# A change to a kernel

A Trainium2 kernel in raw Bass. Each change is traced through the code before it is run; then its result is given, and at the end why.

## The inputs

From the reference program:

~~~python
kernel_name = 'mk_macaron_d1_jaxref_r4_1d1b89'
~~~

The reference program's inputs, by name, type and shape:

~~~text
L0_attn_x: float32 [4, 1024, 256]
L0_attn_Wq: float32 [256, 256]
L0_attn_Wk: float32 [256, 256]
L0_attn_Wv: float32 [256, 256]
L0_attn_Wa: float32 [256, 512]
L0_attn_Wg: float32 [256, 256]
L0_attn_Wo: float32 [256, 256]
L0_attn_ln1_scale: float32 [256]
L0_attn_ln1_bias: float32 [256]
L0_attn_W1: float32 [256, 1024]
L0_attn_b1: float32 [1024]
L0_attn_W2: float32 [1024, 256]
L0_attn_b2: float32 [256]
L0_attn_ln2_scale: float32 [256]
L0_attn_ln2_bias: float32 [256]
L0_ffn_gate_w: float32 [256, 8]
L0_ffn_gate_b: float32 [8]
L0_ffn_w1: float32 [8, 256, 1024]
L0_ffn_b1: float32 [8, 1024]
L0_ffn_w2: float32 [8, 1024, 256]
L0_ffn_b2: float32 [8, 256]
~~~

## The kernel

This version passes the check below. Parts that the changes do not touch are left out, as marked.

~~~python
from contextlib import ExitStack
import concourse.bass as bass
from concourse import mybir
F32 = mybir.dt.float32
F32R = mybir.dt.float32r
BF16 = mybir.dt.bfloat16
I32 = mybir.dt.int32
ALU = mybir.AluOpType
ACT = mybir.ActivationFunctionType
AX = mybir.AxisListType.X
P = 128
BATCH, SEQ, D, F = 4, 1024, 256, 1024
N = BATCH * SEQ
NE, CAP = 8, 160
SLOTS = NE * CAP
KD, KF = D // P, F // P
NT = N // P
BT = 512
JT = BT // P
NB = N // BT
XB = 2
RB = 4
ST = SLOTS // P
GE = 4
NG = NE // GE
# ... lines 26 to 28 left out
QW = QT * P
# ... lines 30 to 38 left out
class Chain:
    def __init__(self, eng, sem):
        self.eng, self.sem, self.base, self.n = eng, sem, 0, 0
    def step(self, ins):
        ins.then_inc(self.sem, 1)
        self.n += 1
        return self.n
    def after(self, n=None):
        n = self.n if n is None else n
        self.eng.wait_ge(self.sem, self.base + n)
    def link(self, ins):
        self.step(ins)
        self.after()
# ... lines 52 to 71 left out
def norm_rows(nc, out, x, mean, rstd):
    return nc.vector.tensor_scalar(out, x, mean, rstd, ALU.subtract, ALU.mult)
def macaron_kernel(nc, x, wq, wk, wv, wa, wg, wo, ln1_s, ln1_b, w1, b1, w2, b2, ln2_s, ln2_b,
                   gate_w, gate_b, ew1, eb1, ew2, eb2, out):
    x_mid = nc.dram_tensor("x_mid", [N, D], F32, kind="Internal").ap()
    z_mid = nc.dram_tensor("z_mid", [N, D], F32, kind="Internal").ap()
# ... lines 78 to 80 left out
    with ctx:
        def sb(name, shape, dt, c=ctx):
            return c.enter_context(nc.sbuf_tensor(name, shape, dt))
        cst = dict(
            ident=sb("ident", [P, P], F32), ident_r=sb("ident_r", [P, P], F32R),
            iota_p=sb("iota_p", [P, P], F32),
            before=sb("before", [P, P], F32),
            ones=sb("ones", [P, P], F32),
            desc=sb("desc", [P, NE], F32),
            first_slot=sb("first_slot", [P, NE], F32),
# ... lines 91 to 93 left out
            not_first=sb("not_first", [P, NE, NT], F32),
            gate_w=sb("gate_w_sb", [P, KD, NE], F32), gate_b=sb("gate_b_sb", [P, NE], F32),
            eb=sb("eb", [NE * KF, P], F32), eb2r=sb("eb2r", [NE * KD, P], F32),
            b1t=sb("b1t", [P, NE * KF], F32), b2t=sb("b2t", [P, NE * KD], F32),
            eps_in=sb("eps_in", [P, ST], F32), eps_ln=sb("eps_ln", [P, ST], F32),
            minus_half=sb("minus_half", [P, ST], F32),
            logits=sb("logits", [P, NT, NE], F32),
# ... lines 101 to 109 left out
        bank = [ctx.enter_context(nc.psum_tensor(f"bank{k}", [P, 512], F32)) for k in range(8)]
        expert_half_step(nc, 0, xf, x_mid, xf, bank, cst, ring0, gate_w, gate_b, ew1, eb1, ew2, eb2, dense,
                         dense_src)
        attention(nc, x_mid, z_mid, outf, bank, cst, dense, b1, b2, ln1_s, ln1_b, ln2_s, ln2_b)
        expert_half_step(nc, 1, outf, outf, None, bank, cst, ring0, gate_w, gate_b, ew1, eb1, ew2, eb2, None,
                         None)
def expert_half_step(nc, turn, src, dst, copy_from, bank, cst, ring0, gate_w, gate_b, ew1, eb1, ew2, eb2,
                     dense, dense_src):
    first = turn == 0
    with ExitStack() as ctx:
        sems = ctx.enter_context(Semaphores(nc))
        def sb(name, shape, dt):
            return ctx.enter_context(nc.sbuf_tensor(f"{name}_{turn}", shape, dt))
# ... lines 123 to 134 left out
        r8 = [scratch[:, k * NT * NE:(k + 1) * NT * NE].rearrange("p (t e) -> p t e", e=NE) for k in range(3)]
        mask = sb("mask", [P, NT, NE], F32)
        tot = sb("tot", [P, NE, NT], F32)
        run = sb("run", [P, NE, NT], F32)
# ... lines 139 to 141 left out
        hot_a = scratch[:, 3 * NT * NE:3 * NT * NE + NT * ST].rearrange("p (t a) -> p t a", a=ST)
# ... lines 143 to 146 left out
        st = sb("st", [P, ST, 6], F32)
        mv = sb("mv", [P, ST, 2], F32)
        spare = sb("spare_v", [P, 1], F32)
        rs = sb("rs", [P, ST], F32)
        if first:
            xc = [sb(f"xc{k}", [P, JT, D], F32) for k in range(RB)]
            xt = [hid[:, k].rearrange("p m n -> p (m n)")[:, 0:KD * BT].rearrange("p (k n) -> p k n", k=KD)
# ... lines 154 to 156 left out
        x_in = [sem(f"x_in{k}") for k in range(RB)]
        copied = sem("copied")
        w_in = [sem(f"w_in{k}") for k in range(GE)]
        raw_in = [sem(f"raw_in{k}") for k in range(RB)]
# ... lines 161 to 163 left out
        gps = sem("gps")
        var_ready, rstd_ready, xn_ready = sem("var_ready"), sem("rstd_ready"), sem("xn_ready")
        tp_ready, xt_ready, lg_ready, lg_done = sem("tp_ready"), sem("xt_ready"), sem("lg_ready"), sem("lg_done")
# ... lines 167 to 178 left out
        def slots(e):
            return slice(e % GE * CAP, (e % GE + 1) * CAP)
        def tiles_done(e):
            return (e + 1) * CAP // P
        def expert_steps():
# ... lines 184 to 186 left out
            for e in range(1, NE):
# ... lines 188 to 195 left out
            yield "down", NE - 1
            for a in range(tiles_done(NE - 3), ST):
# ... lines 198 to 203 left out
        def raw_pieces():
            hi, lo = dense["w_in_h"], dense["w_in_l"]
            wa, wk, wv, wg, wq, wo, w1, w2 = dense_src
            for half in range(2):
                c = slice(half * D, (half + 1) * D)
                yield wa[:, c].rearrange("(k p) n -> p k n", p=P), hi[:, :, c], lo[:, :, c]
            for at, w in ((KK, wk), (VV, wv), (GG, wg), (QQ, wq)):
                c = slice(at * D, (at + 1) * D)
                yield w.rearrange("(k p) n -> p k n", p=P), hi[:, :, c], lo[:, :, c]
            yield wo.rearrange("(k p) n -> p k n", p=P), dense["wo_h"][:], dense["wo_l"][:]
            for part in range(2):
                c = slice(part * F // 2, (part + 1) * F // 2)
                yield w1[:, c].rearrange("(k p) n -> p k n", p=P), dense["w1_h"][:, :, c], dense["w1_l"][:, :, c]
            for part in range(2):
                c = slice(part * KF // 2, (part + 1) * KF // 2)
                yield (w2[part * F // 2:(part + 1) * F // 2, :].rearrange("(k p) n -> p k n", p=P),
                       dense["w2_h"][:, c, :], dense["w2_l"][:, c, :])
        pieces = list(raw_pieces()) if first else []
        def raw_view(n):
            shape = pieces[n][1].shape
            return xc[n % RB][:].rearrange("p a b -> p (a b)")[:, 0:shape[1] * shape[2]].rearrange(
                "p (k n) -> p k n", k=shape[1])
        @block.sync
        def _(sp):
            if first:
                sp.dma_start(cst["gate_w"][:], gate_w.rearrange("(k p) e -> p k e", p=P)).then_inc(gp_in, 16)
# ... lines 230 to 242 stand in the diff
                    sp.wait_ge(down_ready, KD * (e - GE + 1))
                sp.dma_start(w1_of(s), ew1[e].rearrange("(k p) f -> p k f", p=P)).then_inc(w_in[s], 16)
                sp.dma_start(w2_of(s), ew2[e].rearrange("(m p) d -> p m d", p=P)).then_inc(w_in[s], 16)
                if first and e == GE - 1:
                    sp.wait_ge(tp_ready, NB * KD)
                    for n, (piece, _, _) in enumerate(pieces):
                        if n >= RB:
                            sp.wait_ge(raw_done, n + 1 - RB)
                        sp.dma_start(raw_view(n), piece).then_inc(raw_in[n % RB], 16)
                        if n == RB - 1:
                            sp.dma_start(dst, copy_from).then_inc(copied, 16)
        @block.gpsimd
        def _(pool):
            own = Chain(pool, gps)
            if first:
                def put(t, pattern, base=0, rows=0):
                    own.step(nc.gpsimd.iota(t, pattern=pattern, base=base, channel_multiplier=rows,
                                            allow_small_or_imprecise_dtypes=True))
                own.step(nc.gpsimd.memset(cst["ident"][:], 0.0))
                own.step(nc.gpsimd.memset(cst["before"][:], 1.0))
                own.step(nc.gpsimd.memset(cst["ones"][:], 1.0))
                own.step(nc.gpsimd.memset(cst["not_first"][:], 1.0))
                own.step(nc.gpsimd.memset(cst["eps_in"][:], LN_EPS_IN))
                own.step(nc.gpsimd.memset(cst["eps_ln"][:], LN_EPS))
                own.step(nc.gpsimd.memset(cst["minus_half"][:], -0.5))
                put(cst["iota_p"][:], [[1, P]])
                put(cst["desc"][:], [[-1, NE]], base=NE)
                put(cst["first_slot"][:], [[CAP, NE]])
                put(cst["tile_no"][:], [[1, ST]])
                put(cst["tok_t"][:], [[1, NT]], base=1)
                put(cst["tok_p"][:], [[0, 1]], rows=1)
                own.after()
                own.step(nc.gpsimd.affine_select(out=cst["ident"][:], in_=cst["ident"][:], compare_op=ALU.not_equal,
                                                 fill=1.0, base=0, pattern=[[-1, P]], channel_multiplier=1))
                own.step(nc.gpsimd.affine_select(out=cst["before"][:], in_=cst["before"][:], compare_op=ALU.is_gt,
                                                 fill=0.0, base=0, pattern=[[1, P]], channel_multiplier=-1))
# ... lines 279 to 295 stand in the diff
                    nc.gpsimd.indirect_dma_start(
                        out=xg[:, a, :], out_offset=None, in_=src,
                        in_offset=bass.IndirectOffsetOnAxis(ap=idx_g[:, a:a + 1], axis=0)).then_inc(xg_in[a], 16)
            def gathered_rstd(half):
                c = slice(half * GT, (half + 1) * GT)
                pool.wait_ge(gvar_ready, half + 1)
                own.link(nc.gpsimd.tensor_tensor(rs[:, c], mv[:, c, 1], cst["eps_in"][:, c], ALU.add))
                nc.gpsimd.tensor_tensor(rs[:, c], rs[:, c], cst["minus_half"][:, c], ALU.pow).then_inc(grstd_ready, 1)
            gather(range(0, GT + 2))
            gathered_rstd(0)
            gather(range(GT + 2, ST))
            gathered_rstd(1)
            if first:
                pool.wait_ge(copied, 16)
            for a in range(ST):
                pool.wait_ge(xo_ready, a + 1)
                nc.gpsimd.indirect_dma_start(
                    out=dst, out_offset=bass.IndirectOffsetOnAxis(ap=idx_s[:, a:a + 1], axis=0),
                    in_=xo[:, a % GT, :], in_offset=None, bounds_check=N - 1,
                    oob_is_err=False).then_inc(scattered[a % GT], 16)
            for k in range(GT):
                pool.wait_ge(scattered[k], 16 * NG)
        @block.vector
        def _(v):
            own = Chain(v, dve)
            V = nc.vector
            if first:
                v.wait_ge(made, 1)
                own.link(V.tensor_copy(cst["ident_r"][:], cst["ident"][:]))
# ... lines 325 to 372 stand in the diff
                return t[:].unsqueeze(2).to_broadcast([P, NT, NE])
            def small(c):
                return cst[c][:].unsqueeze(1).to_broadcast([P, NT, NE])
            top, total, prob, best, kept, slot, tile_f, row_f = r1
            own.link(V.reduce_max(top[:], lg, AX))
            V.tensor_tensor(r8[0], lg, wide(top), ALU.subtract).then_inc(shifted, 1)
            v.wait_ge(shifted, 1)
            own.link(V.tensor_scalar(r8[1], r8[0], 0.0, None, ALU.is_equal))
            own.link(V.tensor_tensor(r8[1], r8[1], small("desc"), ALU.mult))
            own.link(V.reduce_max(best[:], r8[1], AX))
            V.tensor_tensor(mask[:], r8[1], wide(best), ALU.is_equal).then_inc(mask_ready, 1)
            v.wait_ge(exped, 1)
            own.link(V.reduce_sum(total[:], r8[2], AX))
            own.link(V.reciprocal(prob[:], total[:]))
            v.wait_ge(count_ready, 1)
            pre = bank[3][:, 0:NT * NE].rearrange("p (t e) -> p t e", e=NE)
            own.link(V.tensor_copy(tot[:], bank[3][:, NT * NE:2 * NT * NE].rearrange("p (t e) -> p e t", e=NE)))
            own.link(V.tensor_tensor_scan(run[:].rearrange("p e t -> p (e t)"),
                                          cst["not_first"][:].rearrange("p e t -> p (e t)"),
                                          tot[:].rearrange("p e t -> p (e t)"), 0.0, ALU.mult, ALU.add))
            own.link(V.tensor_tensor(run[:], run[:], tot[:], ALU.subtract))
            own.link(V.tensor_tensor(r8[0], pre, run[:].rearrange("p e t -> p t e"), ALU.add))
            own.link(V.scalar_tensor_tensor(r8[1], r8[0], float(CAP), mask[:], ALU.is_lt, ALU.mult))
            own.link(V.reduce_sum(kept[:], r8[1], AX))
            own.link(V.tensor_tensor(r8[0], r8[0], small("first_slot"), ALU.add))
            own.link(V.tensor_tensor(r8[0], r8[0], r8[1], ALU.mult))
            own.link(V.reduce_sum(slot[:], r8[0], AX))
            own.link(V.tensor_copy(r1i[0][:], slot[:]))
            own.link(V.tensor_scalar(r1i[1][:], r1i[0][:], 7, None, ALU.logical_shift_right))
            own.link(V.tensor_copy(tile_f[:], r1i[1][:]))
            own.link(V.scalar_tensor_tensor(row_f[:], tile_f[:], -float(P), slot[:], ALU.mult, ALU.add))
            own.link(V.tensor_tensor(hot_a, cst["tile_no"][:].unsqueeze(1).to_broadcast([P, NT, ST]),
                                     tile_f[:].unsqueeze(2).to_broadcast([P, NT, ST]), ALU.is_equal))
            own.link(V.tensor_tensor(hot_a, hot_a, kept[:].unsqueeze(2).to_broadcast([P, NT, ST]), ALU.mult))
            own.link(V.tensor_copy(gpart[0][:], prob[:]))
            own.link(V.tensor_tensor(prob[:], prob[:], gpart[0][:], ALU.subtract))
            own.link(V.tensor_copy(gpart[1][:], prob[:]))
            own.link(V.tensor_tensor(gpart[2][:], prob[:], gpart[1][:], ALU.subtract))
            own.step(V.tensor_tensor(val[:, :, 0, :], hot_a,
                                     cst["tok_t"][:].unsqueeze(2).to_broadcast([P, NT, ST]), ALU.mult))
            own.step(V.tensor_scalar(val[:, :, 1, :], hot_a, cst["tok_p"][:, 0:1], None, ALU.mult))
            for k in range(3):
                own.step(V.tensor_tensor(val[:, :, 2 + k, :], hot_a,
                                         gpart[k][:].unsqueeze(2).to_broadcast([P, NT, ST]), ALU.mult))
            V.tensor_tensor(hot[:], cst["iota_p"][:].unsqueeze(1).to_broadcast([P, NT, P]),
                            row_f[:].unsqueeze(2).to_broadcast([P, NT, P]), ALU.is_equal).then_inc(hot_ready, 1)
            v.wait_ge(list_ready, 1)
            own.link(V.tensor_copy(lst[:], bank[3][:, 0:5 * ST].rearrange("p (v a) -> p v a", a=ST)))
            own.link(V.scalar_tensor_tensor(ids[0][:], lst[:, 0, :], float(P), lst[:, 1, :], ALU.mult, ALU.add))
            own.step(V.tensor_scalar(ids[1][:], ids[0][:], float(P), 0.0, ALU.subtract, ALU.max))
            own.link(V.tensor_scalar(ids[2][:], ids[0][:], 0.0, BIG, ALU.is_equal, ALU.mult))
            own.step(V.scalar_tensor_tensor(ids[0][:], ids[0][:], float(P), ids[2][:], ALU.subtract, ALU.add))
            V.tensor_copy(idx_g[:], ids[1][:]).then_inc(idx_ready, 1)
            own.link(V.tensor_tensor(gate[:], lst[:, 2, :], lst[:, 3, :], ALU.add))
            own.step(V.tensor_copy(idx_s[:], ids[0][:]))
            own.link(V.tensor_tensor(gate[:], gate[:], lst[:, 4, :], ALU.add))
            own.link(V.tensor_scalar(gate[:], gate[:], 0.5, None, ALU.mult))
            for half in range(2):
                tiles = range(half * GT, (half + 1) * GT)
                for a in tiles:
                    v.wait_ge(xg_in[a], 16)
                    own.step(V.bn_stats(st[:, a, :], xg[:, a, :]))
                own.after()
                for a in tiles:
                    ins = V.bn_aggr(mv[:, a, :], st[:, a, :])
# ... lines 438 to 442 left out
                for a in tiles:
                    if a >= XB:
                        v.wait_ge(gtp_ready, a - XB + 1)
                    norm_rows(nc, xn[:, a % XB, :], xg[:, a, :], mv[:, a, 0:1],
                              rs[:, a:a + 1]).then_inc(gxn_ready, 1)
            for n, (_, hi, lo) in enumerate(pieces):
                v.wait_ge(raw_in[n % RB], 16 * (n // RB + 1))
                V.tensor_copy(hi, raw_view(n)).then_inc(raw_hi, 1)
                v.wait_ge(raw_hi, n + 1)
                V.tensor_tensor(lo, raw_view(n), hi.bitcast(F32), ALU.subtract).then_inc(raw_done, 1)
            for a in range(ST):
                v.wait_ge(otp_ready, a + 1)
                if a >= GT:
                    v.wait_ge(scattered[a % GT], 16)
                V.scalar_tensor_tensor(xo[:, a % GT, :], bank[6 + a % 2][:, 0:D], gate[:, a:a + 1], xg[:, a, :],
                                       ALU.mult, ALU.add).then_inc(xo_ready, 1)
        @block.scalar
# ... lines 460 to 470 stand in the diff
                act.wait_ge(gtp_ready, a + 1)
                S.activation(xdt[:, :, a * P:(a + 1) * P],
                             bank[6 + a % 2][:, 0:KD * P].rearrange("p (k n) -> p k n", k=KD),
                             ACT.Copy).then_inc(xdt_ready, 1)
            def up(e):
                for m in range(KF):
                    b = m % 4
                    act.wait_ge(up_ready[b], 2 * e + m // 4 + 1)
                    S.activation(hid[:, e % 2, m, :], bank[b][:, 0:CAP], ACT.Gelu_apprx_tanh,
                                 bias=cst["b1t"][:, e * KF + m:e * KF + m + 1]).then_inc(gelu_done[b], 1)
            def down(e):
                if e >= GE:
                    act.wait_ge(otp_ready, -(-(e - GE + 1) * CAP // P))
                for d in range(KD):
                    act.wait_ge(down_ready, e * KD + d + 1)
                    S.activation(eot[:, d, slots(e)], bank[4 + d][:, 0:CAP], ACT.Identity,
                                 bias=cst["b2t"][:, e * KD + d:e * KD + d + 1]).then_inc(eo_done, 1)
            do = dict(turn_in=turn_in, up=up, down=down)
            for name, n in expert_steps():
                if name in do:
                    do[name](n)
        @block.tensor
        def _(pe):
            T = nc.tensor
            ident = cst["ident"]
            if first:
                pe.wait_ge(made, 1)
                pe.wait_ge(gp_in, 64)
                T.transpose(bank[4][:, 0:NE * KF], cst["eb"][:], ident[0:NE * KF, 0:NE * KF])
# ... lines 500 to 524 stand in the diff
            T.matmul(bank[3][:, NT * NE:2 * NT * NE], cst["ones"][:], m2, start=True, stop=True).then_inc(count_ready, 1)
            pe.wait_ge(hot_ready, 1)
            for t in range(NT):
                ins = T.matmul(bank[3][:, 0:5 * ST], hot[:, t, :], val[:, t, :, :].rearrange("p v a -> p (v a)"),
                               start=t == 0, stop=t == NT - 1)
            ins.then_inc(list_ready, 1)
            def turn_in(a):
                pe.wait_ge(gxn_ready, a + 1)
                if a >= 2:
                    pe.wait_ge(xdt_ready, a - 1)
                for d in range(KD):
                    ins = T.transpose(bank[6 + a % 2][:, d * P:(d + 1) * P], xn[:, a % XB, d * P:(d + 1) * P],
                                      ident[:])
                ins.then_inc(gtp_ready, 1)
            def up(e):
                s = e % GE
                pe.wait_ge(w_in[s], e // GE * 32 + 32)
                pe.wait_ge(xdt_ready, -(-(e + 1) * CAP // P))
                for m in range(KF):
# ... lines 544 to 546 left out
                    for k in range(KD):
                        ins = T.matmul(bank[b][:, 0:CAP], w1_of(s)[:, k, m * P:(m + 1) * P],
                                       xdt[:, k, e * CAP:(e + 1) * CAP], start=k == 0, stop=k == KD - 1)
                    ins.then_inc(up_ready[b], 1)
            def down(e):
# ... lines 552 to 555 left out
                for d in range(KD):
                    for m in range(KF):
                        ins = T.matmul(bank[4 + d][:, 0:CAP], w2_of(e % GE)[:, m, d * P:(d + 1) * P],
                                       hid[:, e % 2, m, :], start=m == 0, stop=m == KF - 1)
                    ins.then_inc(down_ready, 1)
            def turn_out(a):
# ... lines 562 to 566 left out
                c = slice(a % GT * P, (a % GT + 1) * P)
                for d in range(KD):
                    ins = T.transpose(bank[6 + a % 2][:, d * P:(d + 1) * P], eot[:, d, c], ident[:])
# ... lines 570 to 573 left out
def attention(nc, x_mid, z_mid, outf, bank, cst, dense, b1, b2, ln1_s, ln1_b, ln2_s, ln2_b):
    with ExitStack() as ctx:
        sems = ctx.enter_context(Semaphores(nc))
        def sb(name, shape, dt=F32):
            return ctx.enter_context(nc.sbuf_tensor(name, shape, dt))
# ... lines 579 to 582 left out
        ident, ident_r = cst["ident"], cst["ident_r"]
        zb = [sb(f"zb{k}", [P, JT, D]) for k in range(2)]
        zt_h, zt_l = sb("zt_h", [P, KD, BT], F32R), sb("zt_l", [P, KD, BT], F32R)
        re, im = sb("re", [P, KD, BT]), sb("im", [P, KD, BT])
        kv = [sb(f"kv{k}", [P, KD, BT]) for k in range(2)]
        qg = [sb(f"qg{k}", [P, KD, BT]) for k in range(2)]
        ta, tb, tg, tc, td = (sb(f"t_{k}", [P, KD, BT]) for k in "abgcd")
        carry = sb("carry", [P, KD, 3])
        yg_h, yg_l = sb("yg_h", [P, KD, BT], F32R), sb("yg_l", [P, KD, BT], F32R)
# ... lines 592 to 607 left out
        spare, spare_v = sb("spare", [P, 1]), sb("spare_w", [P, 1])
        stz, stq = sb("stz", [P, JT, 6]), [sb(f"stq{k}", [P, QT, 6]) for k in range(3)]
        mvz, rsz = sb("mvz", [P, JT, 2]), sb("rsz", [P, JT])
        mvq = [sb(f"mvq{k}", [P, QT, 2]) for k in range(3)]
        rsq = [sb(f"rsq{k}", [P, QT]) for k in range(3)]
        proj = bank[0:2]
        upb = bank[2:4]
        turn_n, turn_x, o_attn, o_ffn = bank[4:8]
        par_in, par_ready = sem("par_in"), sem("par_ready")
        dve, actc, gps = sem("dve_own"), sem("act_own"), sem("gps_own")
# ... lines 618 to 642 left out
        def steps(b, n):
            def at(k, name, j=0):
                if n is None or 0 <= n + k < NB:
# ... lines 646 to 677 left out
            yield from at(-2, "logits", 1)
# ... lines 679 to 702 left out
            yield from at(-1, "logits", 0)
            yield from at(-1, "down", 1)
            yield from at(0, "gated", 1)
        def run(eng, do, own, per):
# ... lines 707 to 712 left out
            first = own.base + own.n - per
            with eng.Fori(1, NB // 2 - 1) as i:
                own.base, own.n = i * per + first, 0
                for k in range(2):
                    go(Block(i, k), None)
                assert own.n == per, own.n
            own.base, own.n = first + (NB // 2 - 1) * per, 0
            for n in range(NB - 2, NB + 2):
# ... lines 721 to 723 left out
        def _(sp):
            sp.dma_start(ln1s_t[:], ln1_s.rearrange("(k p) -> p k", p=P),
                         allow_slow_non_contiguous=True).then_inc(par_in, 16)
            sp.dma_start(ln1b_t[:], ln1_b.rearrange("(k p) -> p k", p=P),
                         allow_slow_non_contiguous=True).then_inc(par_in, 16)
            sp.dma_start(b1_t[:], b1.rearrange("(k p) -> p k", p=P),
                         allow_slow_non_contiguous=True).then_inc(par_in, 16)
            sp.dma_start(ln2s_b[:], ln2_s.partition_broadcast(P)).then_inc(par_in, 16)
            sp.dma_start(ln2b_b[:], ln2_b.partition_broadcast(P)).then_inc(par_in, 16)
            sp.dma_start(b2_raw[0:1, :], b2.partition_broadcast(1)).then_inc(par_in, 16)
            sp.dma_start(b2_raw[32:33, :], b2.partition_broadcast(1)).then_inc(par_in, 16)
            def load_z(b, j):
                rows = x_mid[bass.ds(b.n * BT, BT), :].rearrange("(j p) d -> p j d", p=P)
                if b.c > 1 or not isinstance(b.i, int):
                    sp.wait_ge(zh_ready, (b.n - 1) * KD)
                    sp.wait_ge(z_stored[b.par], b.turn * 16)
                sp.dma_start(zb[b.par][:], rows).then_inc(z_in[b.par], 16)
            def load_quarter(b, q):
                r = bass.ds(b.n * BT + q * QW, QW)
                zrows = z_mid[r, :].rearrange("(j p) d -> p j d", p=P)
                xrows = x_mid[r, :].rearrange("(j p) d -> p j d", p=P)
                wait(sp, z_stored[b.par], b.turn * 16 + 16)
                wait(sp, x_ready, 2 * b.n - 1 + q)
                sp.dma_start(zr[q][:], zrows).then_inc(zr_in[q], 16)
                sp.dma_start(xr[q][:], xrows).then_inc(xr_in[q], 16)
            run(sp, dict(load_z=load_z, load_quarter=load_quarter), Chain(sp, gps), 0)
        @block.gpsimd
        def _(pool):
            G = nc.gpsimd
            own = Chain(pool, gps)
            own.step(G.memset(tiny[:], TINY))
            own.step(G.memset(quarter[:], HALF_PI))
            own.step(G.memset(spare[:], 0.5))
            own.step(G.memset(b2_hl[:].bitcast(F32), 0.0))
            own.step(G.memset(ones_r[:].bitcast(F32), 1.0))
            own.after()
            G.memset(rsz[:], 0.0).then_inc(par_ready, 1)
            def power(rs, mv, eps, n, done):
                own.link(G.tensor_tensor(rs[:], mv[:, :, 1], cst[eps][:, 0:n], ALU.add))
                G.tensor_tensor(rs[:], rs[:], cst["minus_half"][:, 0:n], ALU.pow).then_inc(done, 1)
            def z_stats(b, j):
                pool.wait_ge(zvar, b.n + 1)
                power(rsz, mvz, "eps_in", JT, zrstd)
            def z_norm(b, j):
                rows = z_mid[bass.ds(b.n * BT, BT), :].rearrange("(j p) d -> p j d", p=P)
                pool.wait_ge(z_ready, b.n + 1)
                pool.dma_start(rows, zb[b.par][:]).then_inc(z_stored[b.par], 16)
# ... lines 771 to 773 left out
            def mix_norm(b, q):
                pool.wait_ge(xr_in[q], b.n * 16 + 16)
                G.tensor_tensor(xr[q][:], xr[q][:], ln2b_b[:].unsqueeze(1).to_broadcast([P, QT, D]),
                                ALU.add).then_inc(xb_ready, 1)
# ... lines 778 to 780 left out
            def out_norm(b, q):
                rows = outf[bass.ds(b.n * BT + q * QW, QW), :].rearrange("(j p) d -> p j d", p=P)
                pool.wait_ge(x_ready, 2 * b.n + (q + 1))
                pool.dma_start(rows, xo[:]).then_inc(o_stored, 16)
                pool.wait_ge(var[2], 2 * b.n + (q + 1))
                power(rsq[2], mvq[2], "eps_in", QT, rstd[2])
# ... lines 787 to 789 left out
            pool.wait_ge(o_stored, 16 * 2 * NB)
            for k in range(2):
                pool.wait_ge(z_stored[k], 16 * NB // 2)
        @block.vector
        def _(v):
# ... lines 795 to 799 left out
            own.link(V.tensor_copy(b2_up[32:33, :], b2_raw[32:33, :]))
            own.link(V.tensor_tensor(b2_hl[32:33, :], b2_raw[32:33, :], b2_up[32:33, :].bitcast(F32), ALU.subtract))
            def stats(src, st, mv, n, done):
                for t in range(n):
                    own.step(V.bn_stats(st[:, t, :], src(t)))
                own.after()
                V.memset(spare_v[:], 0.0)
                for t in range(n):
                    ins = V.bn_aggr(mv[:, t, :], st[:, t, :])
# ... lines 809 to 811 left out
            def z_stats(b, j):
                v.wait_ge(z_in[b.par], b.turn * 16 + 16)
                stats(lambda t: zb[b.par][:, t, :], stz, mvz, JT, zvar)
            def z_norm(b, j):
# ... lines 816 to 818 left out
                for t in range(JT):
                    ins = norm_rows(nc, z[:, t, :], z[:, t, :], mvz[:, t, 0:1], rsz[:, t:t + 1])
                    if t < JT - 1:
# ... lines 822 to 828 left out
            def project(b, j):
# ... lines 830 to 837 left out
                if i == 2:
                    v.wait_ge(g_tanh, b.n * 2 + (h + 1))
                    V.scalar_tensor_tensor(g, g, 1.0, proj[0][:], ALU.add, ALU.mult).then_inc(proj_read[0], 1)
# ... lines 841 to 843 left out
            def square(b, j):
                for h in range(KD):
                    v.wait_ge(squares, b.n * 2 + (h + 1))
                    V.tensor_tensor(ta[:, h, :], ta[:, h, :], tb[:, h, :], ALU.add).then_inc(m2_ready, 1)
                    own.step(V.tensor_scalar(tg[:, h, :], re[:, h, :], 0.0, 0.5, ALU.is_ge, ALU.subtract))
            def denominator(b, j):
                own.after()
# ... lines 851 to 853 left out
                for h in range(KD):
                    v.wait_ge(signed, b.n * 2 + (h + 1))
                    V.scalar_tensor_tensor(tc[:, h, :], tg[:, h, :], 2.0, re[:, h, :], ALU.mult,
                                           ALU.add).then_inc(den_done, 1)
            def tangent(b, h):
                v.wait_ge(den_done, b.n * 2 + (h + 1))
                own.link(V.reciprocal(tc[:, h, :], tc[:, h, :]))
                V.tensor_tensor(ta[:, h, :], im[:, h, :], tc[:, h, :], ALU.mult).then_inc(t_done, 1)
            def phase(b, j):
                for h in range(KD):
                    first = 0.0 if b.par == 0 else carry[:, h, 0:1]
                    v.wait_ge(turns, b.n * 2 + (h + 1))
                    V.tensor_tensor_scan(td[:, h, :], ta[:, h, :], ta[:, h, :], first, ALU.add,
                                         ALU.add).then_inc(phi, 1)
# ... lines 868 to 873 left out
            def gate(b, j):
                v.wait_ge(den_done, b.n * 2 + KD)
                for h in hs:
                    v.wait_ge(half_ready, b.n * 2 + (h + 1))
                    own.step(V.scalar_tensor_tensor(tg[:, h, :], tg[:, h, :], 0.0, tb[:, h, :], ALU.is_ge, ALU.add))
            def turned_back(b, j):
                k = kv[b.par]
                v.wait_ge(frac, b.n * 2 + KD)
                if b.par == 0:
                    own.link(V.tensor_copy(carry[:, :, 0:1], ta[:, :, BT - 1:BT]))
# ... lines 884 to 886 left out
                own.after(own.n - KD)
                for h in hs:
                    own.step(V.tensor_tensor(tb[:, h, :], tc[:, h, :], k[:, h, :], ALU.mult))
            def scan(b, part):
                k = kv[b.par]
                out, src = (k, ta) if part == 0 else (ta, tb)
                own.after()
                for h in hs:
                    first = 0.0 if b.par == 0 else carry[:, h, 1 + part:2 + part]
                    own.step(V.tensor_tensor_scan(out[:, h, :], tg[:, h, :], src[:, h, :], first, ALU.mult, ALU.add))
            def rotate(b, j):
                k = kv[b.par]
                own.after()
                if b.par == 0:
                    own.step(V.tensor_copy(carry[:, :, 1:2], k[:, :, BT - 1:BT]))
                    own.step(V.tensor_copy(carry[:, :, 2:3], ta[:, :, BT - 1:BT]))
                    own.after()
# ... lines 904 to 907 left out
            def gated(b, part):
                k, g = kv[b.par], qg[b.par]
                if part == 0:
                    own.after()
                    for h in hs:
                        own.step(V.tensor_tensor(k[:, h, :], k[:, h, :], ta[:, h, :], ALU.add))
                    for h in hs:
                        own.after(own.n - 1 + h)
# ... lines 916 to 922 left out
            def mix_stats(b, q):
# ... lines 924 to 927 left out
                V.tensor_tensor(vn[:], o_attn[:].rearrange("p (t d) -> p t d", t=QT), zr[q][:],
                                ALU.add).then_inc(o_attn_read, 1)
                v.wait_ge(o_attn_read, quarter_no + 1)
                stats(lambda t: vn[:, t, :], stq[0], mvq[0], QT, var[0])
            def mix_norm(b, q):
# ... lines 933 to 935 left out
                for t in range(QT):
                    ins = norm_rows(nc, vn[:, t, :], vn[:, t, :], mvq[0][:, t, 0:1], rsq[0][:, t:t + 1])
# ... lines 938 to 945 left out
            def up(b, j):
                q, m = divmod(j, KF // 2)
                v.wait_ge(gelu_done[m % 2], b.n * 4 + (2 * q + m // 2 + 1))
                pair = slice(2 * m, 2 * m + 2)
                V.tensor_tensor(ht_l[:, pair, :], hf[m % 2][:], ht_h[:, pair, :].bitcast(F32),
# ... lines 951 to 964 left out
            def out_norm(b, q):
# ... lines 966 to 969 left out
                for t in range(QT):
                    ins = V.scalar_tensor_tensor(xo[:, t, :], xo[:, t, :], rsq[1][:, t:t + 1], xr[q][:, t, :],
                                                 ALU.mult, ALU.add)
# ... lines 973 to 977 left out
            def next_norm(b, q):
# ... lines 979 to 982 left out
                for t in range(QT):
                    ins = norm_rows(nc, x3[:, t, :], xo[:, t, :], mvq[2][:, t, 0:1], rsq[2][:, t:t + 1])
# ... lines 985 to 987 left out
            def logits(b, q):
                v.wait_ge(lgq_ready, b.n * 2 + (q + 1))
                V.tensor_tensor(cst["logits"][:, bass.ds(b.n * JT + q * QT, QT), :],
                                turn_x[:, 0:QT * NE].rearrange("p (t e) -> p t e", e=NE),
                                cst["gate_b"][:].unsqueeze(1).to_broadcast([P, QT, NE]), ALU.add).then_inc(lgq_done, 1)
            per_block = (2 * JT - 1) + (JT - 1) + 10 * KD
            per_quarter = (2 * QT - 1) + (QT - 1) + (3 * QT - 2) + (3 * QT - 2) + (QT - 1)
            run(v, dict(z_stats=z_stats, z_norm=z_norm, z_low=z_low, project=project, square=square,
                        denominator=denominator, tangent=tangent, phase=phase, turns=whole, gate=gate,
                        turned_back=turned_back, scan=scan, rotate=rotate, gated=gated, mix_stats=mix_stats, mix_norm=mix_norm, mix_split=mix_split,
                        up=up, out_stats=out_stats, out_norm=out_norm, next_norm=next_norm, logits=logits),
                own, 2 * (per_block + 2 * per_quarter) + 3)
        @block.scalar
        def _(act):
            S = nc.scalar
# ... lines 1003 to 1005 left out
            def z_turn(b, j):
                for k in range(KD):
                    act.wait_ge(proj_ready[k], b.n * 7 + 1)
                    S.activation(zt_h[:, k, :], proj[k][:], ACT.Copy).then_inc(zh_ready, 1)
            def project(b, j):
# ... lines 1011 to 1015 left out
                if i == 0:
                    if later:
                        wait(act, den_done, b.n * 2 + (h - 1))
                    S.activation(re[:, h, :], proj[0][:], ACT.Copy).then_inc(proj_read[0], 1)
# ... lines 1020 to 1022 left out
                    S.activation(im[:, h, :], proj[1][:], ACT.Copy).then_inc(proj_read[1], 1)
                if i == 1:
                    if b.c > 1 or not isinstance(b.i, int):
                        wait(act, yg_done, b.n * 2 + (h - 3))
                    S.activation(k, proj[0][:], ACT.Copy).then_inc(proj_read[0], 1)
                if i == 2:
                    S.activation(g, proj[0][:], ACT.Tanh, scale=0.5).then_inc(g_tanh, 1)
            def square(b, j):
                act.wait_ge(proj_read[0], b.n * 7 + 5)
                act.wait_ge(proj_read[1], b.n * 7 + 5)
                for h in range(KD):
                    if b.c > 0 or not isinstance(b.i, int):
                        wait(act, yg_done, b.n * 2 + (h - 1))
                    own.step(S.activation(ta[:, h, :], re[:, h, :], ACT.Square))
                    S.activation(tb[:, h, :], im[:, h, :], ACT.Square).then_inc(squares, 1)
            def root(b, j):
                for h in range(KD):
                    act.wait_ge(m2_ready, b.n * 2 + (h + 1))
                    S.activation(ta[:, h, :], ta[:, h, :], ACT.Sqrt, bias=tiny[:, 0:1]).then_inc(rho, 1)
                own.step(S.activation(spare[:], tiny[:], ACT.Gelu_apprx_tanh))
            def phase(b, j):
                own.step(S.activation(spare[:], tiny[:], ACT.Sin))
                for h in range(KD):
                    act.wait_ge(t_done, b.n * 2 + (h + 1))
                    own.step(S.activation(ta[:, h, :], ta[:, h, :], ACT.Arctan))
                for h in range(KD):
                    own.after(own.n - 1 + h)
                    S.activation(ta[:, h, :], ta[:, h, :], ACT.Copy, scale=0.15915494309189535).then_inc(turns, 1)
            def rounding(b, j):
                for h in range(KD):
                    act.wait_ge(phi, b.n * 2 + (h + 1))
                    S.activation(tc[:, h, :], td[:, h, :], ACT.Copy, bias=ROUND).then_inc(rounded, 1)
            def whole(b, j):
                for h in range(KD):
                    act.wait_ge(frac, b.n * 2 + (h + 1))
                    own.step(S.activation(td[:, h, :], ta[:, h, :], ACT.Abs))
                    own.step(S.activation(tc[:, h, :], ta[:, h, :], ACT.Sin, scale=TWO_PI))
                    own.after(own.n - 1)
                    S.activation(td[:, h, :], td[:, h, :], ACT.Sin, scale=-TWO_PI, bias=quarter[:, 0:1]).then_inc(trig, 1)
                own.step(S.activation(spare[:], tiny[:], ACT.Gelu_apprx_tanh))
            def gate_half(b, j):
                for h in range(KD):
                    act.wait_ge(signed, b.n * 2 + (h + 1))
                    own.step(S.activation(tb[:, h, :], tg[:, h, :], ACT.Tanh))
                for h in range(KD):
                    own.after(own.n - 1 + h)
                    S.activation(tb[:, h, :], tb[:, h, :], ACT.Copy, scale=0.5, bias=-0.5).then_inc(half_ready, 1)
            def gated(b, part):
                if part == 1:
                    return
                for h in range(KD):
                    act.wait_ge(ygf, b.n * 2 + (h + 1))
                    wait(act, wo_ready, b.n * 2)
                    S.activation(yg_h[:, h, :], ta[:, h, :], ACT.Copy).then_inc(ygh, 1)
            def mix_turn(b, q):
# ... lines 1078 to 1081 left out
                for out in (yf, yt_h[q]):
                    for k in range(KD):
                        ins = S.activation(out[:, k, :], turn_n[:, k * QW:(k + 1) * QW], ACT.Identity,
# ... lines 1085 to 1088 left out
            def up(b, j):
# ... lines 1090 to 1092 left out
                for t in range(2):
                    ins = S.activation(hf[m % 2][:, t, :], upb[m % 2][:, t * QW:(t + 1) * QW],
                                       ACT.Gelu_apprx_tanh, bias=b1_t[:, 2 * m + t:2 * m + t + 1])
                    own.step(ins)
                own.after()
                S.activation(ht_h[:, 2 * m:2 * m + 2, :], hf[m % 2][:], ACT.Copy).then_inc(gelu_done[m % 2], 1)
            def next_turn(b, q):
# ... lines 1100 to 1102 left out
                S.activation(x3t[:].rearrange("p k n -> p (k n)"), turn_x[:], ACT.Copy).then_inc(x3t_done, 1)
# ... lines 1104 to 1107 left out
        def _(pe):
            T = nc.tensor
            pe.wait_ge(par_ready, 1)
            def split_matmul(out, left, right, start, stop):
                T.matmul(out, left[0], right[0], start=start, stop=False)
                T.matmul(out, left[0], right[1], start=False, stop=False)
                return T.matmul(out, left[1], right[0], start=False, stop=stop)
            def z_turn(b, j):
                pe.wait_ge(z_ready, b.n + 1)
                for k in range(KD):
                    wait(pe, proj_read[k], b.n * 7)
                    for t in range(JT):
                        ins = T.transpose(proj[k][:, t * P:(t + 1) * P], zb[b.par][:, t, k * P:(k + 1) * P], ident[:])
                    ins.then_inc(proj_ready[k], 1)
            def project(b, j):
# ... lines 1123 to 1125 left out
                for n in range(2):
                    wait(pe, proj_read[n], b.n * 7 + (1 + 3 * h + i))
                    c = slice((2 * i + n) * D + h * P, (2 * i + n) * D + (h + 1) * P)
# ... lines 1129 to 1132 left out
            def wo(b, q):
# ... lines 1134 to 1136 left out
                for t in range(QT):
                    c = slice((q * QT + t) * P, (q * QT + t + 1) * P)
# ... lines 1139 to 1142 left out
            def mix_turn(b, q):
# ... lines 1144 to 1146 left out
                for k in range(KD):
                    for t in range(QT):
                        ins = T.transpose(turn_n[:, k * QW + t * P:k * QW + (t + 1) * P], vn[:, t, k * P:(k + 1) * P],
                                          ident[:])
                ins.then_inc(nt_ready, 1)
            def up(b, j):
# ... lines 1153 to 1156 left out
                for t in range(2):
                    c = slice((2 * m + t) * P, (2 * m + t + 1) * P)
# ... lines 1159 to 1186 left out
            def logits(b, q):
# ... lines 1188 to 1213 left out
~~~

## The check

Each version is built for the chip and then run in the instruction-level simulator with its race detector on. The run must end, and the outputs must be finite and agree with the reference within bounds. A version can fail by a data race, a semaphore race, a deadlock, NaN or inf, wrong values, a read of memory that it has not written, or a refusal by the build. The simulator fills memory that was never written with NaN and refuses most reads of bytes that still belong to an earlier tile. The race detector takes semaphore waits and drains, with what follows from them, as order. Queue order serves between TensorE's matmuls and transposes, except in the row-tile case below; on another engine it does not order a compute instruction's write after an earlier compute instruction's read, whatever the distance. It also counts as data races, when nothing orders them, two engines on one PSUM bank and 32-partition quadrant, reads included; two matmuls from different row tiles of one tiling mode into one bank and quadrant; and two Pool instructions in which different Q7 cores both read or both write the same 16 partitions, the cores being counted from each operand's start partition. A wait on an engine's compute instruction covers its earlier compute instructions. Most reads of SBUF or PSUM bytes last written under another tensor's name are refused, padding included.

## Change 1, to the kernel above

~~~diff
--- before.py
+++ after.py
@@ -230,13 +230,11 @@
                 sp.dma_start(cst["gate_b"][:], gate_b.partition_broadcast(P)).then_inc(gp_in, 16)
                 sp.dma_start(cst["eb"][:], eb1.rearrange("e (m p) -> (e m) p", p=P)).then_inc(gp_in, 16)
                 sp.dma_start(cst["eb2r"][:], eb2.rearrange("e (m p) -> (e m) p", p=P)).then_inc(gp_in, 16)
-                for k in range(RB):
-                    sp.dma_start(xc[k][:], src[k * BT:(k + 1) * BT, :].rearrange("(j p) d -> p j d", p=P)).then_inc(x_in[k], 16)
-                with sp.Fori(1, NB // RB) as i:
-                    for k in range(RB):
-                        rows = src[bass.ds(i * (RB * BT) + k * BT, BT), :].rearrange("(j p) d -> p j d", p=P)
-                        sp.wait_ge(tp_ready, i * (RB * KD) + (k + 1 - RB) * KD)
-                        sp.dma_start(xc[k][:], rows).then_inc(x_in[k], 16)
+                for n in range(NB):
+                    if n >= RB:
+                        sp.wait_ge(tp_ready, KD * (n - RB + 1))
+                    sp.dma_start(xc[n % RB][:], src[n * BT:(n + 1) * BT, :].rearrange("(j p) d -> p j d", p=P)).then_inc(
+                        x_in[n % RB], 16)
             for e in range(NE):
                 s = e % GE
                 if e >= GE:
@@ -279,17 +277,12 @@
                 own.step(nc.gpsimd.memset(cst["not_first"][:, :, 0:1], 0.0))
                 own.after()
                 nc.gpsimd.memset(rs[:], 0.0).then_inc(made, 1)
-                own.base, own.n = own.n, 0
-                start = own.base
-                with pool.Fori(0, NB // 2) as i:
-                    for k in range(2):
-                        js = slice(k * JT, (k + 1) * JT)
-                        pool.wait_ge(var_ready, i * 2 + (k + 1))
-                        nc.gpsimd.tensor_tensor(rs[:, js], mv[:, js, 1], cst["eps_in"][:, js], ALU.add).then_inc(gps, 1)
-                        pool.wait_ge(gps, i * 2 + (start + k + 1))
-                        nc.gpsimd.tensor_tensor(rs[:, js], rs[:, js], cst["minus_half"][:, js],
-                                                ALU.pow).then_inc(rstd_ready, 1)
-                own.base, own.n = start + NB, 0
+                for n in range(NB):
+                    js = slice(n % 2 * JT, (n % 2 + 1) * JT)
+                    pool.wait_ge(var_ready, n + 1)
+                    own.link(nc.gpsimd.tensor_tensor(rs[:, js], mv[:, js, 1], cst["eps_in"][:, js], ALU.add))
+                    nc.gpsimd.tensor_tensor(rs[:, js], rs[:, js], cst["minus_half"][:, js],
+                                            ALU.pow).then_inc(rstd_ready, 1)
             pool.wait_ge(idx_ready, 1)
             def gather(tiles):
                 for a in tiles:
@@ -325,48 +318,38 @@
                 v.wait_ge(bt_ready, 1)
                 own.step(V.tensor_copy(cst["b1t"][:], bank[4][:, 0:NE * KF]))
                 V.tensor_copy(cst["b2t"][:], bank[4][:, NE * KF:NE * (KF + KD)]).then_inc(bt_done, 1)
-                own.base, own.n = own.n, 0
-                start, per = own.base, 2 * JT - 1
-                with v.Fori(0, NB // RB) as i:
-                    own.base, own.n = i * (RB * per) + start, 0
-                    def row_stats(k):
-                        js = range(k % 2 * JT, (k % 2 + 1) * JT)
-                        v.wait_ge(x_in[k], 16 * i + 16)
-                        if k >= 2:
-                            v.wait_ge(xn_ready, RB * i + (k - 1))
-                        for t, j in enumerate(js):
-                            own.step(V.bn_stats(st[:, j, :], xc[k][:, t, :]))
-                        own.after()
-                        V.memset(spare[:], 0.0)
-                        for j in js:
-                            ins = V.bn_aggr(mv[:, j, :], st[:, j, :])
-                            if j < js[-1]:
-                                own.step(ins)
-                        ins.then_inc(var_ready, 1)
-                    def row_norm(k):
-                        v.wait_ge(rstd_ready, RB * i + (k + 1))
-                        v.wait_ge(var_ready, RB * i + (k + 1))
-                        for t in range(JT):
-                            j = k % 2 * JT + t
-                            ins = norm_rows(nc, xc[k][:, t, :], xc[k][:, t, :], mv[:, j, 0:1], rs[:, j:j + 1])
-                        ins.then_inc(xn_ready, 1)
-                    def row_logits(k):
-                        v.wait_ge(lg_ready, RB * i + (k + 1))
-                        lg = bank[2 + k % 2][:, 0:JT * NE].rearrange("p (j e) -> p j e", e=NE)
-                        gb = cst["gate_b"][:].unsqueeze(1).to_broadcast([P, JT, NE])
-                        V.tensor_tensor(cst["logits"][:, bass.ds(i * (RB * JT) + k * JT, JT), :], lg, gb,
-                                        ALU.add).then_inc(lg_done, 1)
-                    for k in range(0, RB, 2):
-                        row_stats(k)
-                        row_stats(k + 1)
-                        if k:
-                            row_logits(k - 2)
-                            row_logits(k - 1)
-                        row_norm(k)
-                        row_norm(k + 1)
-                    row_logits(RB - 2)
-                    row_logits(RB - 1)
-                own.base, own.n = start + NB * per, 0
+                def row_stats(n):
+                    js = range(n % 2 * JT, (n % 2 + 1) * JT)
+                    v.wait_ge(x_in[n % RB], 16 * (n // RB) + 16)
+                    if n >= 2:
+                        v.wait_ge(xn_ready, n - 1)
+                    for t, j in enumerate(js):
+                        own.step(V.bn_stats(st[:, j, :], xc[n % RB][:, t, :]))
+                    own.after()
+                    for j in js:
+                        ins = V.bn_aggr(mv[:, j, :], st[:, j, :])
+                        if j < js[-1]:
+                            own.step(ins)
+                    ins.then_inc(var_ready, 1)
+                def row_norm(n):
+                    v.wait_ge(rstd_ready, n + 1)
+                    v.wait_ge(var_ready, n + 1)
+                    for t in range(JT):
+                        j = n % 2 * JT + t
+                        ins = norm_rows(nc, xc[n % RB][:, t, :], xc[n % RB][:, t, :], mv[:, j, 0:1], rs[:, j:j + 1])
+                    ins.then_inc(xn_ready, 1)
+                def row_logits(n):
+                    v.wait_ge(lg_ready, n + 1)
+                    lg = bank[2 + n % 2][:, 0:JT * NE].rearrange("p (j e) -> p j e", e=NE)
+                    gb = cst["gate_b"][:].unsqueeze(1).to_broadcast([P, JT, NE])
+                    V.tensor_tensor(cst["logits"][:, n * JT:(n + 1) * JT, :], lg, gb, ALU.add).then_inc(lg_done, 1)
+                for n in range(NB + 3):
+                    if n < NB:
+                        row_stats(n)
+                    if 1 <= n <= NB:
+                        row_norm(n - 1)
+                    if n >= 3:
+                        row_logits(n - 3)
                 v.wait_ge(lg_done, NB)
             lg = cst["logits"][:]
             def wide(t):
@@ -460,11 +443,10 @@
         def _(act):
             S = nc.scalar
             if first:
-                with act.Fori(0, NB // 2) as i:
-                    for k in range(2):
-                        for d in range(KD):
-                            act.wait_ge(tp_ready, 2 * KD * i + (k * KD + d + 1))
-                            S.activation(xt[k][:, d, :], bank[4 * k + d][:], ACT.Copy).then_inc(xt_ready, 1)
+                for n in range(NB):
+                    for d in range(KD):
+                        act.wait_ge(tp_ready, KD * n + d + 1)
+                        S.activation(xt[n % 2][:, d, :], bank[4 * (n % 2) + d][:], ACT.Copy).then_inc(xt_ready, 1)
             act.wait_ge(shifted, 1)
             S.activation(r8[2], r8[0], ACT.Exp).then_inc(exped, 1)
             def turn_in(a):
@@ -500,25 +482,29 @@
                 T.transpose(bank[4][:, NE * KF:NE * (KF + KD)], cst["eb2r"][:],
                             ident[0:NE * KD, 0:NE * KD]).then_inc(bt_ready, 1)
                 pe.wait_ge(bt_done, 1)
-                with pe.Fori(0, NB // RB) as i:
-                    for pair in range(0, RB, 2):
-                        for k in (pair, pair + 1):
-                            pe.wait_ge(xn_ready, RB * i + (k + 1))
-                            for d in range(KD):
-                                for j in range(JT):
-                                    ins = T.transpose(bank[4 * (k % 2) + d][:, j * P:(j + 1) * P],
-                                                      xc[k][:, j, d * P:(d + 1) * P], ident[:])
-                                ins.then_inc(tp_ready, 1)
-                        for k in (pair, pair + 1):
-                            pe.wait_ge(xt_ready, RB * KD * i + (k + 1) * KD)
-                            if k >= 2:
-                                pe.wait_ge(lg_done, RB * i + (k - 1))
-                            for j in range(JT):
-                                for d in range(KD):
-                                    ins = T.matmul(bank[2 + k % 2][:, j * NE:(j + 1) * NE],
-                                                   xt[k % 2][:, d, j * P:(j + 1) * P],
-                                                   cst["gate_w"][:, d, :], start=d == 0, stop=d == KD - 1)
-                            ins.then_inc(lg_ready, 1)
+                def row_turn(n):
+                    pe.wait_ge(xn_ready, n + 1)
+                    if n >= 2:
+                        pe.wait_ge(xt_ready, KD * (n - 1))
+                    for d in range(KD):
+                        for j in range(JT):
+                            ins = T.transpose(bank[4 * (n % 2) + d][:, j * P:(j + 1) * P],
+                                              xc[n % RB][:, j, d * P:(d + 1) * P], ident[:])
+                        ins.then_inc(tp_ready, 1)
+                def row_logits(n):
+                    pe.wait_ge(xt_ready, KD * (n + 1))
+                    if n >= 2:
+                        pe.wait_ge(lg_done, n - 1)
+                    for j in range(JT):
+                        for d in range(KD):
+                            ins = T.matmul(bank[2 + n % 2][:, j * NE:(j + 1) * NE], xt[n % 2][:, d, j * P:(j + 1) * P],
+                                           cst["gate_w"][:, d, :], start=d == 0, stop=d == KD - 1)
+                    ins.then_inc(lg_ready, 1)
+                for n in range(NB + 1):
+                    if n < NB:
+                        row_turn(n)
+                    if n >= 1:
+                        row_logits(n - 1)
             pe.wait_ge(mask_ready, 1)
             m2 = mask[:].rearrange("p t e -> p (t e)")
             T.matmul(bank[3][:, 0:NT * NE], cst["before"][:], m2, start=True, stop=True)
~~~

### Trace

1. The hunks in order.
 - sync: the peeled loads and the `sp.Fori` become `for n in range(NB)`; touches `xc`, `x_in`, `tp_ready`.
 - gpsimd: the `pool.Fori` becomes 8 unrolled trips; touches `rs`, `mv`, `gps`, `var_ready`, `rstd_ready`.
 - vector: the `v.Fori` becomes a skewed loop of 11 trips (stats n, norm n-1, logits n-3), and `V.memset(spare[:], 0.0)` goes; touches `st`, `mv`, `rs`, `xc`, `cst["logits"]`, banks 2 and 3, `dve`.
 - scalar: the loop is unrolled; touches `xt`, banks 0, 1, 4, 5, `tp_ready`, `xt_ready`.
 - tensor: pairs become `row_turn(n)` followed by `row_logits(n-1)`, with a new `xt_ready` wait.

2. Constants: NB = 4096/512 = 8, RB = 4, KD = 2, JT = 4. No tensor, shape or dtype is new, so no space sum arises and every operand stays of its earlier kind.

3. Loads. Blocks 0 to 3 go out without a wait. Block 4 waits `KD * (n - RB + 1)` = 2, block 5 waits 4, block 7 waits 8. Does block 4 overwrite `xc[0]` while it is in use? `tp_ready` reaches 2 at the second group of transposes of block 0, which is the last reader. PE had waited `xn_ready` 1, and that covers the VectorE statistics and in-place norm. The old loop gave 8 + (0-3)*2 = 2 for the same block, so the counts agree.

4. `x_in[0]` receives two DMAs. Can the second help meet the wait for 16? It is issued only after `tp_ready` 2, which follows the wait `16 * (n // RB) + 16` = 16 through norm and transposes. Block 4 then waits 32. The Trainium skill's DMA page warns about two DMAs in flight on one semaphore; here they are never in flight together.

5. Pool. Trip n uses tile columns 0-3 or 4-7 and waits `var_ready` n+1: trip 0 waits 1, trip 4 waits 5, trip 7 waits 8. `own.link` increments `gps` and waits base + n. The old reset moved `own.n` into `base` and ended with start + NB; now base stays and n grows by 8, the same sum. The pow follows the add through that wait, as it should.

6. Does Pool's add for trip 2 overwrite `rs` columns still read by `row_norm(0)`? Trip 2 needs `var_ready` 3, signalled by the last `bn_aggr` of `row_stats(2)`, which comes after `v.wait_ge(xn_ready, n - 1)` = 1, raised by the last instruction of `row_norm(0)`. A wait on an engine's compute instruction covers its earlier compute instructions, so all four reads are done. For trip 7 the wait is `xn_ready` 6, block 5. Trips 0 and 1 follow the initial memset through `made`, which VectorE awaited.

7. Vector slots. `row_stats(2)` writes `st` and `mv` columns 0-3. Earlier readers are `bn_aggr` of block 0 (reads `st`), `row_norm(0)` and Pool's add (read `mv`). The `xn_ready` 1 wait covers both VectorE readers; Pool's add precedes the pow whose `rstd_ready` 1 was awaited in `row_norm(0)`. All ordered.

8. Removed `V.memset(spare[:], 0.0)`. It stood between `own.after()` and the first `bn_aggr`. Does the statistics read now come too early? `own.after()` waits the full `dve` count, including all four `bn_stats`, so the read-after-write rests on a semaphore. The Trainium skill's VectorE page says a semaphore removes the stale read, and an intervening op is another way; the wait remains. Nothing printed reads `spare`.

9. Chain counts. Each block steps 4 `bn_stats` and 3 `bn_aggr`, 7 = 2*JT-1; the last `bn_aggr` goes to `var_ready`. After 8 blocks n = start + 56, equal to the old start + NB*per. At block 1 `own.after()` waits start + 11 (7 + 4), with all 11 issued. `row_norm(n)` waits both `rstd_ready` n+1 and `var_ready` n+1, which closes `mv` visibility and the in-place write of `xc` after `bn_stats`.

10. Scalar. Block n, half d waits 2n+d+1 : 1, 2, then 9, 10 for block 4, then 15, 16. Is `xt[n % 2]` overwritten while PE still reads block n-2? PE order is turn 0, turn 1, logits 0, turn 2, logits 1, turn 3. `row_logits(0)` is issued before `row_turn(2)`, and the scalar write for block 2 needs `tp_ready` 5, raised in `row_turn(2)`. The wait covers the earlier matmuls, which the Trainium skill says complete in program order. For block 7, logits 5 precedes turn 7 likewise.

11. PE banks. Turns use banks 0, 1 (even) and 4, 5 (odd); logits use 2 and 3. `row_turn(2)` waits `xt_ready` 2, both copies of block 0 finished; `row_turn(7)` waits 12, blocks 0 to 5. That releases the banks before the rewrite. Bank 4's first use follows `bt_done` 1, which covers both bias copies.

12. Logits banks. `row_logits(2)` on PE rewrites bank 2 after `lg_done` 1, and `row_logits(7)` rewrites bank 3 after `lg_done` 6. VectorE then reads only the other bank, or one already signalled by `lg_ready`. Each column group starts with d == 0 and closes before the next opens, so clearing bits of the bank does no harm to finished columns.

13. Could the skew stall? Vector trip 3 runs logits 0: PE reaches that after turn 1, which needs `xn_ready` 2 from trip 2. Vector trip 4 needs load 4, which needs turn 0, which needs the norm in trip 1. In trip 8 vector runs norm 7 and logits 5; PE then turns 7 and needs `lg_done` 6 for logits 7, which trip 8 supplies. Trips 9 and 10 finish logits 6 and 7, giving `lg_done` 8. At trip 7, load 7 needs turn 3; PE must have passed logits 2, which needs `lg_done` 1 from trip 3. No cycle.

14. Afterwards: `v.wait_ge(lg_done, NB)` still precedes routing, so bank 3 is free before `mask_ready` lets PE write the counts. The weight pieces still wait `tp_ready` 16 = 8*2 before reusing `xc`. All 8 logits slices `n * JT` to 28..32 are written. The inner functions on vector and PE live in separate closures, and the dropped `start` and `per` are used in no printed line.

15. Weighing: no fault was found. The riskiest new access is the scalar write of `xt[n % 2]` against the matmuls of block n-2, closed by `act.wait_ge(tp_ready, KD * n + d + 1)` together with the PE order. The removed memset is second, closed by `own.after()`. The forecast is that the version passes.

Verdict before the run: it passes the check (chance of passing: 93 in 100).

### Result

The version passed the check.

## Why change 1 passed

A near version deadlocked:

~~~text
DeadlockException: Deadlock detected!
simulate(): machine quiescent with 63 timeline(s) still parked — deadlock:
  core 0 I-144: parked on SemWait { wait: SyncWait { sync_type: semaphore, id: 119, ant_name: Some("var_ready_0"), wait_mode: sem_ge_imm, wait_value: Some(4), wait_reg: None }, receive_overhead_ns: 35 }
  core 0 I-294: parked on SemWait { wait: SyncWait { sync_type: semaphore, id: 124, ant_name: Some("lg_ready_0"), wait_mode: sem_ge_imm, wait_value: Some(1), wait_reg: None }, receive_overhead_ns: 7 }
[cut]
~~~

From that version to this one:

~~~diff
--- before.py
+++ after.py
@@ -344,11 +344,11 @@
                     gb = cst["gate_b"][:].unsqueeze(1).to_broadcast([P, JT, NE])
                     V.tensor_tensor(cst["logits"][:, n * JT:(n + 1) * JT, :], lg, gb, ALU.add).then_inc(lg_done, 1)
-                for n in range(NB + 2):
+                for n in range(NB + 3):
                     if n < NB:
                         row_stats(n)
-                    if n >= 2:
-                        row_logits(n - 2)
                     if 1 <= n <= NB:
                         row_norm(n - 1)
+                    if n >= 3:
+                        row_logits(n - 3)
                 v.wait_ge(lg_done, NB)
             lg = cst["logits"][:]
~~~

The place most easily broken is where the delay of VectorE's `row_logits` meets PE's order. PE issues `row_turn(0)`, `row_turn(1)`, then `row_logits(0)`, so `lg_ready` 1 comes only after `pe.wait_ge(xn_ready, n + 1)` has met 2, that is after `row_norm(1)`. Each engine issues its stream in order, so VectorE must issue `row_norm(1)` before it waits `lg_ready` 1. This follows from the code.

The passing loop does so: trip 2 ends in `row_norm(n - 1)`, and `row_logits(n - 3)` first runs in trip 3.

The near version ran `row_logits(n - 2)` ahead of `row_norm(n - 1)`. In trip 2 VectorE issued `row_stats(2)`, raising `var_ready` to 3, then waited `lg_ready` 1 with `row_norm(1)` still behind it. The message shows `lg_ready_0` waiting for 1, and `var_ready_0` waiting for 4, likely Pool's trip 3, whose `row_stats(3)` was never reached. PE's wait on `xn_ready` 2 is likely among the cut lines.

The trace in hindsight. The forecast was right. Step 13 decided it: "PE reaches that after turn 1, which needs `xn_ready` 2 from trip 2" is the dependence the near version broke. One later line there is false: "PE must have passed logits 2, which needs `lg_done` 1 from trip 3". `row_turn(3)` is issued before `row_logits(2)`; before load 7 PE need only have passed `row_logits(1)`, which has no `lg_done` wait. Step 10 gives that order correctly, and the no-cycle finding stands. Step 15 names the `xt` write and the removed memset as the riskiest places and leaves out the skew, though the skew is where the near version failed. The pass settles both for the simulator; the chip was not run.

To carry over. When a loop over several engines is re-skewed by hand, write out each engine's issue order for the first trips and check that no engine waits on a result that needs work placed later in its own stream.
